# A change to a kernel

A Trainium2 kernel in raw Bass. Each change is traced through the code before it is run; then its result is given, and at the end why.

## The kernel

This version passes the check below. Parts that the changes do not touch are left out, as marked.

~~~python
from contextlib import ExitStack
import numpy as np
import concourse.bass as bass
from concourse import mybir
ALU = mybir.AluOpType
ACT = mybir.ActivationFunctionType
AX = mybir.AxisListType
F32 = mybir.dt.float32
F32R = mybir.dt.float32r
P = 128
TWO_PI = 2 * np.pi
TURN = 1 / TWO_PI
# ... lines 13 to 19 left out
def xattn_ffn(nc, x, ctx_rows, w_sim, b_sim, W_qv, b_qv, W1, b1, theta, w_real, w_imag, W2, b2, out):
    B, R, D = x.shape
    J = ctx_rows.shape[1]
    F = W1.shape[1]
    C = D // P
    RT = R // P
    FT = F // P
    CR = 112
# ... lines 28 to 34 stand in the diff
    out_rows = out.rearrange("b (t p) d -> b p t d", p=P)
    ctx_flat = ctx_rows.rearrange("b j d -> (b j) d")
    w1_dram = W1.rearrange("(c p) f -> p c f", p=P)
    w2_dram = W2.rearrange("(f p) d -> f p d", p=P)
    wqv_dram = W_qv.rearrange("(q c p) d -> q p c d", q=4, p=P)
    w2_split = nc.dram_tensor("w2_split", [FT, P, 2 * D], F32).ap()
    wq_split = nc.dram_tensor("wq_split", [C, P, 2 * D], F32).ap()
    hq_split = nc.dram_tensor("hq_split", [B * J, 2 * D], F32).ap()
    hqw_split = nc.dram_tensor("hqw_split", [B * J, 2 * D], F32).ap()
    g_split = nc.dram_tensor("g_split", [P, 2 * C, B * J], F32).ap()
    v_dram = nc.dram_tensor("v_dram", [B * J, 1], F32).ap()
    with ExitStack() as ctx:
        def sb(name, shape, dt=F32):
            return ctx.enter_context(nc.sbuf_tensor(name, shape, dt))
        def psum(name, shape):
            return ctx.enter_context(nc.psum_tensor(name, shape, F32))
        def sem(name):
            return ctx.enter_context(nc.semaphore(name))
        acc = psum("acc", [P, RT, D])
        hid = psum("hid", [P, 2, R])
        mis = psum("mis", [P, 2, 512])
        w1_sb = sb("w1_sb", [P, C, F])
        w1s = sb("w1s", [P, 2, 2, C, P], F32R)
        w2s = sb("w2s", [P, 4, 2, D], F32R)
# ... lines 59 to 61 left out
        T = sb("T", [P, 2, 2, C, R], F32R)
        X = sb("X", [P, 2, RT, D])
        xin = sb("xin", [P, 2, D])
        h2 = sb("h2", [P, 2, R])
        ph = sb("ph", [P, 2, R])
        kk = sb("kk", [P, R])
# ... lines 68 to 79 stand in the diff
        hqs = sb("hqs", [P, 2, D], F32R)
# ... lines 81 to 87 stand in the diff
        kth = sb("kth", [P, FT])
        arg = sb("arg", [P, 2, FT])
        trig = sb("trig", [P, 2, FT])
# ... lines 91 to 97 stand in the diff
        mscale = sb("mscale", [P, RT, 3])
        quarter = sb("quarter", [P, RT])
# ... lines 100 to 110 left out
        hb = sb("hb", [P, C])
        s_const = sem("s_const"); s_w1 = sem("s_w1"); s_w03 = sem("s_w03"); s_ident0 = sem("s_ident0")
# ... lines 113 to 124 stand in the diff
        act_hi = sem("act_hi"); act_lo = sem("act_lo"); ffn2_done = sem("ffn2_done")
        a_evac = sem("a_evac"); b_evac = sem("b_evac"); out_stored = sem("out_stored")
        ctx_in = sem("ctx_in"); xin_in = [sem(f"xin_in{i}") for i in range(2)]; x_in = sem("x_in")
        wq_in = [sem(f"wq_in{i}") for i in range(2)]
        st1 = sem("st1"); mo1 = sem("mo1"); rs1 = sem("rs1"); xn1 = sem("xn1"); tr1 = sem("tr1")
        t1_hi = sem("t1_hi"); t1_lo = sem("t1_lo"); sim_done = sem("sim_done"); simt_done = sem("simt_done")
        simr_done = sem("simr_done"); rmax_done = sem("rmax_done"); shift_done = sem("shift_done")
        exp_done = sem("exp_done"); rsum_done = sem("rsum_done"); rrec_done = sem("rrec_done")
        prob_done = sem("prob_done"); mbc_done = sem("mbc_done"); gmax_done = sem("gmax_done")
        ebc_done = sem("ebc_done"); erec_done = sem("erec_done"); at_done = sem("at_done")
        at_hi = sem("at_hi"); at_lo = sem("at_lo"); hqh_done = sem("hqh_done"); full_done = sem("full_done")
        hbr_done = sem("hbr_done"); hb_done = sem("hb_done")
        w0t_done = sem("w0t_done"); w0_hi = sem("w0_hi"); w0_lo = sem("w0_lo")
        prt_done = sem("prt_done"); pr_hi = sem("pr_hi"); pr_lo = sem("pr_lo")
        chunk_done = sem("chunk_done"); att_done = sem("att_done")
# ... lines 140 to 142 left out
        def need(eng, s, count):
            if isinstance(count, int) and count <= 0:
                return
            eng.wait_ge(s, count)
        def settle(eng):
            eng.wait_ge(s_ident, 1)
        def batches(eng, attention_first, body, rest):
            attention_first()
            body(0, 0, True, False)
            with eng.Fori(0, (B - 2) // 2) as i:
                body(2 * i + 1, 1, False, False)
# ... lines 154 to 159 stand in the diff
            col = lambda v: v.rearrange("(t p) -> t p", p=P)
            at = lambda k, n: tmp_w[k:k + n, 0:P]
            row = lambda v, n: v.rearrange("(a d) -> a d", a=1).to_broadcast([n, D])
            sp.dma_start(X[:, 1], wqv_dram[1]).then_inc(s_w1q_raw, 16)
            consts = [(at(0, FT), col(theta)), (at(FT, FT), col(w_real)), (at(2 * FT, FT), col(w_imag)),
                      (at(3 * FT, FT), col(b1)), (at(4 * FT, C), col(w_sim[0:D])),
                      (at(4 * FT + C, C), col(w_sim[2 * D:3 * D])),
                      (bsim[:], b_sim.rearrange("(a d) -> a d", a=1).to_broadcast([P, 1])),
# ... lines 168 to 210 stand in the diff
                sp.dma_start(w2s[:, f % 4].bitcast(F32).rearrange("p a d -> p (a d)"), w2_split[f]
                             ).then_inc(w2_in[f % 4], 16)
            def ctx_load(n):
# ... lines 214 to 220 stand in the diff
                             ).then_inc(ctx_in, 16)
            def xin_load(n, t):
                if t < 2:
                    need(sp, tr2, RT * n - 2 + t + 1)
                else:
                    sp.wait_ge(tr1, RT * n + t - 1)
                sp.dma_start(xin[:, t % 2], x_rows[bass.ds(n, 1), :, t].rearrange("b p d -> (b p) d")
                             ).then_inc(xin_in[t % 2], 16)
# ... lines 229 to 232 left out
            def wq_load(n, c):
                if c < 2:
                    need(sp, att_done, RT * n)
                else:
                    sp.wait_ge(chunk_done, (C - 1) * n + c - 1)
                sp.dma_start(wqs[:, c % 2].bitcast(F32).rearrange("p a d -> p (a d)"), wq_split[c]
                             ).then_inc(wq_in[c % 2], 16)
            def store(b, par):
                sp.wait_ge(b_evac, RT * (b + 1))
# ... lines 242 to 267 stand in the diff
                    if f == 5:
                        x_load(n, pn)
                    if f == NA - 2:
                        wq_load(n, 0)
                        wq_load(n, 1)
                    if f == NA:
# ... lines 274 to 280 left out
        def _(pe):
            def three(dst, w_hi, w_lo, m_hi, m_lo, start, stop, done=None):
                pe.matmul(dst, w_hi, m_hi, start=start, stop=False)
                pe.matmul(dst, w_hi, m_lo, start=False, stop=False)
                mm = pe.matmul(dst, w_lo, m_hi, start=False, stop=stop)
                if done is not None:
                    mm.then_inc(done, 1)
            pe.wait_ge(s_ident, 1)
# ... lines 289 to 309 stand in the diff
                need(pe, h2_done, g - 1)
                if f == 0:
                    pe.wait_ge(t2_lo, RT * (b + 1))
                w = w1s[:, f % 2]
                for c in range(C):
                    three(hid[:, f % 2], w[:, 0, c], w[:, 1, c], T[:, par, 0, c], T[:, par, 1, c],
# ... lines 316 to 330 left out
            def transpose_rows(n, t, ready, done, left):
                pe.wait_ge(ready, RT * n + t + 1)
                need(pe, *left)
                for c in range(C):
                    tr = pe.transpose(mis[:, t % 2, c * P:(c + 1) * P], xin[:, t % 2, c * P:(c + 1) * P], ident[:])
# ... lines 336 to 346 left out
            def sim_rows(n):
                pe.wait_ge(simt_done, n + 1)
                for t in range(RT):
                    tr = pe.transpose(mis[:, 1, t * J:(t + 1) * J], simt[:, t * P:(t + 1) * P], ident[0:J, 0:J])
                tr.then_inc(simr_done, 1)
            def spread_max(n):
                pe.wait_ge(rmax_done, n + 1)
                for t in range(RT):
                    tr = pe.transpose(mis[:, 0, t * P:(t + 1) * P], rmax[:, t:t + 1].to_broadcast([P, P]), ident[:])
                tr.then_inc(mbc_done, 1)
            def prob_turn(n):
                pe.wait_ge(prob_done, n + 1)
                for t in range(RT):
                    tr = pe.transpose(mis[0:J, 1, t * P:(t + 1) * P], prob[:, t], ident[:])
                tr.then_inc(at_done, 1)
            def hq_hat(n, c):
# ... lines 363 to 367 left out
                hq = hqs[0:J, :, c * P:(c + 1) * P]
# ... lines 369 to 408 left out
            def body(b, par, first, last):
                n, pn = b + 1, 1 - par
                for f in range(FT):
                    hidden(b, f, par)
                    if not last:
# ... lines 414 to 418 left out
                            tr_first(n, 3)
                        if f == 4:
# ... lines 421 to 447 stand in the diff
            batches(pe, attention_first, body, rest)
        @block.scalar
        def _(sc):
            for c in range(C):
                if c == 0:
                    sc.wait_ge(s_w1q_raw, 16)
# ... lines 454 to 474 stand in the diff
                nc.scalar.copy(w1s[:, f % 2, 0], w1_sb[:, :, f * P:(f + 1) * P]).then_inc(w1_hi, 1)
            def phase_and_hidden(b, f):
                g = FT * b + f
                sc.wait_ge(hid_done, g + 1)
                need(sc, q_done, g - 1)
                nc.scalar.activation(ph[:, f % 2], hid[:, f % 2], ACT.Identity, bias=hbias[:, f:f + 1],
                                     scale=HSCALE).then_inc(t_done, 1)
                need(sc, act_lo, g - 1)
                nc.scalar.activation(h2[:, f % 2], hid[:, f % 2], ACT.Identity, bias=b1c[:, f:f + 1],
                                     scale=1.0).then_inc(h2_done, 1)
            def relu_high(g, f):
                sc.wait_ge(q_done, g + 1)
                need(sc, ffn2_done, g - 3)
                nc.scalar.activation(act[:, f % 4, 0], h2[:, f % 2], ACT.Relu).then_inc(act_hi, 1)
            def sine(b, f):
                sc.wait_ge(r_done, FT * b + f + 1)
                nc.scalar.activation(ph[:, f % 2], ph[:, f % 2], ACT.Sin, scale=TWO_PI_BELOW).then_inc(s_done, 1)
            def turned_high(n, t, par, ready, done):
                sc.wait_ge(ready, RT * n + t + 1)
                nc.scalar.copy(T[:, par, 0, :, t * P:(t + 1) * P],
# ... lines 495 to 501 stand in the diff
                nc.scalar.activation(prob[:], prob[:], ACT.Exp).then_inc(exp_done, 1)
                sc.wait_ge(gmax_done, n + 1)
                nc.scalar.activation(e_bc[:], mis[:, 0], ACT.Exp, bias=gmax[:], scale=1.0, accum_out=esum[:]
                                     ).then_inc(ebc_done, 1)
            def prob_high(n):
                sc.wait_ge(at_done, n + 1)
                nc.scalar.copy(at_s[:, 0], mis[0:J, 1]).then_inc(at_hi, 1)
            def w0_high(n, c):
                sc.wait_ge(w0t_done, C * n + c + 1)
# ... lines 511 to 523 stand in the diff
                for t in range(RT):
                    turned_high(0, t, 0, tr2, t2_hi)
                sc.wait_ge(s_w1, 16)
                w1_high(0, 0, True)
                w1_high(1, 1, True)
            def body(b, par, first, last):
                n, pn = b + 1, 1 - par
                for f in range(FT):
# ... lines 532 to 543 left out
                    if f == 3:
                        turned_high(n, 2, pn, tr1, t1_hi)
                        turned_high(n, 3, pn, tr1, t1_hi)
                    if f == 4:
                        sim_bias(n)
                    if f == 6:
# ... lines 550 to 566 stand in the diff
                relu_high(FT * B - 1, FT - 1)
            batches(sc, attention_first, body, rest)
        @block.vector
        def _(ve):
# ... lines 571 to 575 left out
            def low(dst, value, high):
                return ve.tensor_tensor(dst, value, high.bitcast(F32), ALU.subtract)
# ... lines 578 to 593 left out
            link(ve.tensor_tensor(camp[:], trig[:, 1], wre[:], ALU.mult))
            link(ve.tensor_tensor(kth[:], trig[:, 0], wim[:], ALU.mult))
            link(ve.tensor_tensor(camp[:], camp[:], kth[:], ALU.add))
            link(ve.scalar_tensor_tensor(out=camp[:], in0=camp[:], scalar=0.1, in1=wim[:],
                                         op0=ALU.mult, op1=ALU.mult))
# ... lines 599 to 622 stand in the diff
                ve.scalar_tensor_tensor(out=h2[:, f % 2], in0=ph[:, f % 2], scalar=camp[:, f:f + 1],
                                        in1=h2[:, f % 2], op0=ALU.mult, op1=ALU.add).then_inc(q_done, 1)
            def reduce_phase(b, f):
                g = FT * b + f
                ve.wait_ge(t_done, g + 1)
                need(ve, r_done, g)
                ve.tensor_scalar(kk[:], ph[:, f % 2], ROUND, -ROUND, ALU.add, ALU.add).then_inc(k_done, 1)
                ve.wait_ge(k_done, g + 1)
                ve.tensor_tensor(ph[:, f % 2], ph[:, f % 2], kk[:], ALU.subtract).then_inc(r_done, 1)
# ... lines 632 to 636 left out
            def stats_first(n, t):
                ve.wait_ge(xin_in[t % 2], 16 * (RT // 2 * n + t // 2 + 1))
                ve.bn_stats(st[:, t], xin[:, t % 2]).then_inc(st1, 1)
            def norm_first(n, t):
                ve.wait_ge(rs1, RT // 2 * n + t // 2 + 1)
                ve.tensor_scalar(xin[:, t % 2], xin[:, t % 2], mv[:, t, 1:2], rstd[:, t:t + 1],
                                 ALU.subtract, ALU.mult).then_inc(xn1, 1)
# ... lines 644 to 654 left out
            def probabilities(n):
# ... lines 656 to 662 left out
                ve.tensor_tensor(prob[:], prob[:], rrec[:].unsqueeze(2).to_broadcast([P, RT, J]), ALU.mult
# ... lines 664 to 666 left out
            def prob_low(n):
                ve.wait_ge(at_hi, n + 1)
# ... lines 669 to 677 stand in the diff
                ve.wait_ge(erec_done, n + 1)
                ve.tensor_scalar(hb[:], hb_raw[:], erec[:], None, ALU.mult).then_inc(hb_done, 1)
            def w0_chunk(n, c):
                if c == 0:
                    ve.wait_ge(hb_done, n + 1)
                need(ve, w0_lo, C * n + c)
                ve.scalar_tensor_tensor(out=tmp_w[:], in0=w3_sb[:, c], scalar=hb[:, c:c + 1], in1=w0_sb[:, c],
                                        op0=ALU.mult, op1=ALU.add).then_inc(w0t_done, 1)
            def w0_low(n, c):
                ve.wait_ge(w0_hi, C * n + c + 1)
# ... lines 688 to 704 stand in the diff
                w0_chunk(n, c)
                pr_chunk(n, c)
                w0_low(n, c)
                pr_low_(n, c)
            def evacuate(par, t, done):
                ve.tensor_tensor(X[:, par, t], X[:, par, t], acc[:, t], ALU.add).then_inc(done, 1)
# ... lines 711 to 715 left out
            def stats_second(n, par):
                for t in range(RT):
                    ve.wait_ge(x2_done, RT * n + t + 1)
                    ve.bn_stats(st[:, t], X[:, par, t]).then_inc(st2, 1)
            def norm_second(n, par, t):
                ve.wait_ge(rs2, n + 1)
                if t >= 2:
                    ve.wait_ge(tr2, RT * n + t - 1)
                ve.tensor_scalar(xin[:, t % 2], X[:, par, t], mv[:, t, 1:2], rstd[:, t:t + 1],
                                 ALU.subtract, ALU.mult).then_inc(xn2, 1)
# ... lines 726 to 730 left out
            def add_last_part(b, par, whole):
                ve.wait_ge(ffn2_done, FT * (b + 1))
                if whole:
                    ve.wait_ge(xb2_done, b + 1)
                else:
                    ve.wait_ge(a_evac, RT * (b + 1))
                for t in range(RT):
                    evacuate(par, t, b_evac)
# ... lines 739 to 759 left out
            def body(b, par, first, last):
                n, pn = b + 1, 1 - par
                for f in range(FT):
# ... lines 763 to 789 stand in the diff
                    if f == 5:
                        row_max(n)
                    if f == 6:
# ... lines 793 to 816 stand in the diff
                g = FT * B - 1
                sine_term(g, FT - 1)
                relu_low(g, FT - 1)
                add_last_part(B - 1, (B - 1) % 2, True)
            batches(ve, attention_first, body, rest)
        @block.gpsimd
        def _(po):
            po.memset(ident[:], 0.0).then_inc(s_ident0, 1)
            po.memset(mhalf[:], -0.5).then_inc(s_mhalf, 1)
            po.memset(eps_t[:], EPS).then_inc(s_mhalf, 1)
            po.memset(quarter[:], 0.25).then_inc(s_mhalf, 1)
            po.memset(mscale[:, :, 0:2], 0.5).then_inc(s_mhalf, 1)
            po.memset(mscale[:, :, 2:3], 1.0 / D).then_inc(s_mhalf, 1)
# ... lines 830 to 838 stand in the diff
                po.wait_ge(w1_hi, g + 1)
                po.tensor_tensor(w1s[:, f % 2, 1], w1_sb[:, :, f * P:(f + 1) * P], w1s[:, f % 2, 0].bitcast(F32),
                                 ALU.subtract).then_inc(w1_lo, 1)
            def moments(t0, t1, stats_done, stats_count, step, count, done):
                po.wait_ge(stats_done, stats_count)
                halves = st[:, t0:t1].rearrange("p t (h k) -> p t h k", h=2)
                po.tensor_tensor(mv[:, t0:t1], halves[:, :, 0], halves[:, :, 1], ALU.add).then_inc(step, 1)
                po.tensor_tensor(dev[:, t0:t1], halves[:, :, 0, 1], halves[:, :, 1, 1], ALU.subtract).then_inc(step, 1)
                po.wait_ge(step, count - 3)
# ... lines 848 to 850 left out
                po.tensor_tensor(dev[:, t0:t1], dev[:, t0:t1], quarter[:, t0:t1], ALU.mult).then_inc(step, 1)
                po.wait_ge(step, count)
                po.tensor_tensor(vareps[:, t0:t1], mv[:, t0:t1, 2], dev[:, t0:t1], ALU.add).then_inc(step, 1)
                po.wait_ge(step, count + 1)
                po.tensor_tensor(vareps[:, t0:t1], vareps[:, t0:t1], eps_t[:, t0:t1], ALU.add).then_inc(step, 1)
                po.wait_ge(step, count + 2)
                po.tensor_tensor(rstd[:, t0:t1], vareps[:, t0:t1], mhalf[:, t0:t1], ALU.pow).then_inc(done, 1)
            def deviation_first(n, half):
# ... lines 859 to 873 stand in the diff
                po.tensor_tensor(X[:, par], X[:, par], bqv_bc[:].unsqueeze(1).to_broadcast([P, RT, D]), ALU.add
                                 ).then_inc(xb_done, 1)
            def add_b2(n, par):
                po.wait_ge(xn2, RT * (n + 1))
                po.tensor_tensor(X[:, par], X[:, par], b2_bc[:].unsqueeze(1).to_broadcast([P, RT, D]), ALU.add
                                 ).then_inc(xb2_done, 1)
            def attention_first():
# ... lines 881 to 890 stand in the diff
                w1_low(0, 0)
                w1_low(1, 1)
            def body(b, par, first, last):
# ... lines 894 to 918 stand in the diff
                        add_b2(n, pn)
            batches(po, attention_first, body, lambda: None)
# ... lines 921 to 938 left out
~~~

## The check

Each version is built for the chip and then run in the instruction-level simulator with its race detector on. The run must end, and the outputs must be finite and agree with the reference within bounds. A version can fail by a data race, a semaphore race, a deadlock, NaN or inf, wrong values, a read of memory that it has not written, or a refusal by the build. The simulator fills memory that was never written with NaN and refuses most reads of bytes that still belong to an earlier tile.

## Change 1, to the kernel above

~~~diff
--- before.py
+++ after.py
@@ -28,7 +28,7 @@
     CN = B * J // CR
     NV = 4 * FT + 2 * C
     LAG = 3
-    NA = 9
+    NA = 10
     HSCALE = float(0.1 * TURN)
     assert R == 512 and D == 512 and CN * CR == B * J and FT % 4 == 0 and B % 2 == 0
     x_rows = x.rearrange("b (t p) d -> b p t d", p=P)
@@ -68,12 +68,11 @@
         act = sb("act", [P, 4, 2, R], F32R)
         prs = sb("prs", [P, 2, 2, R], F32R)
         w0s = sb("w0s", [P, 2, 2, D], F32R)
-        full = sb("full", [P, R])
+        full = sb("full", [P, C, R])
         tmp_w = sb("tmp_w", [P, D])
-        tmp_p = sb("tmp_p", [P, R])
         bqv_bc = sb("bqv_bc", [P, D])
         b2_bc = sb("b2_bc", [P, D])
-        simt = sb("simt", [J, R])
+        simt = tmp_w[0:J]
         prob = sb("prob", [P, RT, J])
         at_s = sb("at_s", [J, 2, R], F32R)
         e_bc = sb("e_bc", [P, R])
@@ -81,7 +80,7 @@
         hqw = sb("hqw", [P, 2, D], F32R)
         gs = sb("gs", [P, 2 * C, J], F32R)
         ident = sb("ident", [P, P])
-        vj = sb("vj", [P, 1])
+        vj = sb("vj", [P, 2])
         cols = sb("cols", [P, NV])
         phase, wre, wim, b1c = (cols[:, k * FT:(k + 1) * FT] for k in range(4))
         w1c, w3c = (cols[:, 4 * FT + k * C:4 * FT + (k + 1) * C] for k in range(2))
@@ -91,7 +90,7 @@
         hbias = sb("hbias", [P, FT])
         camp = sb("camp", [P, FT])
         bsim = sb("bsim", [P, 1])
-        vraw = sb("vraw", [P, 1])
+        vraw = sb("vraw", [P, 2])
         st = sb("st", [P, RT, 6])
         mv = sb("mv", [P, RT, 3])
         dev = sb("dev", [P, RT])
@@ -113,12 +112,12 @@
         s_ident = sem("s_ident"); s_chain = sem("s_chain"); s_args = sem("s_args"); s_trig = sem("s_trig")
         s_consts = sem("s_consts"); s_mhalf = sem("s_mhalf"); s_cols = sem("s_cols"); s_w1q_raw = sem("s_w1q_raw")
         s_w1q_hi = sem("s_w1q_hi"); s_w1q_lo = sem("s_w1q_lo")
-        c_raw = sem("c_raw"); c_hqhi = sem("c_hqhi"); c_hqlo = sem("c_hqlo"); c_vr = sem("c_vr"); c_v = sem("c_v")
-        c_stored = sem("c_stored"); c_tr = sem("c_tr"); c_thi = sem("c_thi"); c_tlo = sem("c_tlo")
+        c_raw = [sem(f"c_raw{i}") for i in range(2)]; c_hqhi = sem("c_hqhi"); c_hqlo = sem("c_hqlo"); c_vr = sem("c_vr"); c_v = sem("c_v")
+        c_stored = [sem(f"c_stored{i}") for i in range(2)]; c_tr = sem("c_tr"); c_thi = sem("c_thi"); c_tlo = sem("c_tlo")
         c_g = sem("c_g"); c_ghi = sem("c_ghi"); c_glo = sem("c_glo"); c_mm = sem("c_mm")
         c_whi = sem("c_whi"); c_wlo = sem("c_wlo")
-        r_raw = [sem(f"r_raw{i}") for i in range(2)]; r_hi = sem("r_hi"); r_lo = sem("r_lo")
-        r_stored = [sem(f"r_stored{i}") for i in range(2)]
+        r_raw = [sem(f"r_raw{i}") for i in range(4)]; r_hi = sem("r_hi"); r_lo = sem("r_lo")
+        r_stored = [sem(f"r_stored{i}") for i in range(4)]
         w1_hi = sem("w1_hi"); w1_lo = sem("w1_lo"); w2_in = [sem(f"w2_in{i}") for i in range(4)]
         hid_done = sem("hid_done"); t_done = sem("t_done"); h2_done = sem("h2_done"); k_done = sem("k_done")
         r_done = sem("r_done"); s_done = sem("s_done"); q_done = sem("q_done")
@@ -154,6 +153,19 @@
                 body(2 * i + 2, 0, False, False)
             body(B - 1, (B - 1) % 2, False, True)
             rest()
+        def context_steps(eng, step):
+            step(0, 0, 0, False)
+            step(1, 0, 1, False)
+            with eng.Fori(1, CN // 2) as i:
+                step(2 * i, i, 0, False)
+                step(2 * i + 1, i, 1, False)
+            step(CN - 1, CN // 2, 0, True)
+        c_rows = [X[0:CR, 0, q] for q in range(2)]
+        c_split = [hqs[0:CR], prs[0:CR, 0]]
+        c_turned = [act[:, 2 * q, :, 0:C * CR] for q in range(2)]
+        c_gfull = [ph[:, q, 0:C * CR] for q in range(2)]
+        c_gsplit = [act[:, 2 * q + 1, :, 0:C * CR] for q in range(2)]
+        c_product = [hqw[0:CR], prs[0:CR, 1]]
         block = ctx.enter_context(nc.Block())
         @block.sync
         def _(sp):
@@ -168,43 +180,46 @@
                       (e_bc[:], row(w_sim[D:2 * D], P)), (bqv_bc[:], row(b_qv, P)), (b2_bc[:], row(b2, P))]
             for dst, src in consts:
                 sp.dma_start(dst, src).then_inc(s_const, 16)
-            with sp.Fori(0, CN) as i:
-                need(sp, c_hqlo, i)
-                need(sp, c_vr, i)
-                need(sp, c_tr, i)
-                sp.dma_start(X[0:CR, 0, 0], ctx_flat[bass.ds(i * CR, CR), :]).then_inc(c_raw, 16)
-                sp.wait_ge(c_hqlo, i + 1)
-                sp.dma_start(hq_split[bass.ds(i * CR, CR), :],
-                             hqs[0:CR].bitcast(F32).rearrange("p a d -> p (a d)")).then_inc(c_stored, 16)
+            def rows_in(s, q):
+                if not (isinstance(s, int) and s < 2):
+                    need(sp, c_hqlo, s - 1)
+                    need(sp, c_vr, s - 1)
+                    need(sp, c_tr, s - 1)
+                sp.dma_start(c_rows[q], ctx_flat[bass.ds(s * CR, CR), :]).then_inc(c_raw[q], 16)
+            def rows_step(s, i, q, last):
+                if not last:
+                    rows_in(s + 1, 1 - q)
+                rows = bass.ds(s * CR, CR)
+                sp.wait_ge(c_hqlo, s + 1)
+                sp.dma_start(hq_split[rows, :], c_split[q].bitcast(F32).rearrange("p a d -> p (a d)")
+                             ).then_inc(c_stored[q], 16)
                 settle(sp)
-                sp.wait_ge(c_v, i + 1)
-                sp.dma_start(v_dram[bass.ds(i * CR, CR), :], vj[0:CR]).then_inc(c_stored, 16)
-                sp.wait_ge(c_glo, i + 1)
+                sp.wait_ge(c_v, s + 1)
+                sp.dma_start(v_dram[rows, :], vj[0:CR, q:q + 1]).then_inc(c_stored[q], 16)
+                sp.wait_ge(c_glo, s + 1)
                 for a in range(2):
-                    sp.dma_start(g_split[:, a * C:(a + 1) * C, bass.ds(i * CR, CR)],
-                                 act[:, 1, a, 0:C * CR].bitcast(F32).rearrange("p (c j) -> p c j", c=C)
-                                 ).then_inc(c_stored, 16)
-                sp.wait_ge(c_wlo, i + 1)
-                sp.dma_start(hqw_split[bass.ds(i * CR, CR), :],
-                             hqw[0:CR].bitcast(F32).rearrange("p a d -> p (a d)")).then_inc(c_stored, 16)
+                    sp.dma_start(g_split[:, a * C:(a + 1) * C, rows],
+                                 c_gsplit[q][:, a].bitcast(F32).rearrange("p (c j) -> p c j", c=C)
+                                 ).then_inc(c_stored[q], 16)
+                sp.wait_ge(c_wlo, s + 1)
+                sp.dma_start(hqw_split[rows, :], c_product[q].bitcast(F32).rearrange("p a d -> p (a d)")
+                             ).then_inc(c_stored[q], 16)
+            rows_in(0, 0)
+            context_steps(sp, rows_step)
             sp.dma_start(w0_sb[:], wqv_dram[0]).then_inc(s_w03, 16)
             sp.dma_start(w3_sb[:], wqv_dram[3]).then_inc(s_w03, 16)
-            sp.dma_start(w1_sb[:], w1_dram).then_inc(s_w1, 16)
-            def weight_in(k, src):
-                need(sp, r_lo, k - 1)
-                sp.dma_start(X[:, 0, 2 + k % 2], src).then_inc(r_raw[k % 2], 16)
-            def weight_out(k, dst):
+            def weight_in(k):
+                if k < 4:
+                    sp.wait_ge(s_w1q_lo, C)
+                else:
+                    sp.wait_ge(r_lo, k - 3)
+                sp.dma_start(X[:, 1, k % 4], wqv_dram[2, :, k] if k < C else w2_dram[k - C]
+                             ).then_inc(r_raw[k % 4], 16)
+            def weight_out(k):
                 sp.wait_ge(r_lo, k + 1)
-                sp.dma_start(dst, w2s[:, k % 2].bitcast(F32).rearrange("p a d -> p (a d)")
-                             ).then_inc(r_stored[k % 2], 16)
-            for k in range(C + FT + 1):
-                if k < C + FT:
-                    weight_in(k, wqv_dram[2, :, k] if k < C else w2_dram[k - C])
-                if k >= 1:
-                    weight_out(k - 1, wq_split[k - 1] if k - 1 < C else w2_split[k - 1 - C])
-            sp.wait_ge(c_stored, 16 * 5 * CN)
-            for a in range(2):
-                sp.wait_ge(r_stored[a], 16 * (C + FT) // 2)
+                sp.dma_start(wq_split[k] if k < C else w2_split[k - C],
+                             w2s[:, k % 4].bitcast(F32).rearrange("p a d -> p (a d)")
+                             ).then_inc(r_stored[k % 4], 16)
             def w2_load(b, f):
                 g = FT * b + f
                 need(sp, ffn2_done, g - 3)
@@ -214,7 +229,7 @@
                 need(sp, att_done, RT * n)
                 rows = bass.ds(n * J, J)
                 sp.dma_start(gs[:].bitcast(F32), g_split[:, :, rows]).then_inc(ctx_in, 16)
-                sp.dma_start(vj[0:J], v_dram[rows, :]).then_inc(ctx_in, 16)
+                sp.dma_start(vj[0:J, 0:1], v_dram[rows, :]).then_inc(ctx_in, 16)
                 sp.dma_start(hqs[0:J].bitcast(F32).rearrange("p a d -> p (a d)"), hq_split[rows, :]
                              ).then_inc(ctx_in, 16)
                 sp.dma_start(hqw[0:J].bitcast(F32).rearrange("p a d -> p (a d)"), hqw_split[rows, :]
@@ -242,26 +257,43 @@
                 sp.dma_start(out_rows[bass.ds(b, 1)].rearrange("b p t d -> (b p) t d"), X[:, par]
                              ).then_inc(out_stored, 16)
             def attention_first():
-                ctx_load(0)
                 xin_load(0, 0)
                 xin_load(0, 1)
+                for q in range(2):
+                    sp.wait_ge(c_stored[q], 16 * 5 * ((CN + 1 - q) // 2))
+                ctx_load(0)
                 x_load(0, 0)
+                for k in range(4):
+                    weight_in(k)
                 xin_load(0, 2)
                 xin_load(0, 3)
-                for c in range(C):
+                for k in range(C + FT):
+                    weight_out(k)
+                    if k + 4 < C + FT:
+                        weight_in(k + 4)
+                    if k == 7:
+                        for c in range(2):
+                            sp.wait_ge(r_stored[c], 16)
+                            wq_load(0, c)
+                sp.dma_start(w1_sb[:], w1_dram).then_inc(s_w1, 16)
+                for c in range(2, C):
+                    sp.wait_ge(r_stored[c], 16)
                     wq_load(0, c)
+                for a in range(4):
+                    sp.wait_ge(r_stored[a], 16 * (C + FT) // 4)
             def body(b, par, first, last):
                 n, pn = b + 1, 1 - par
                 for f in range(FT):
+                    if f == 0 and not last:
+                        xin_load(n, 0)
+                        xin_load(n, 1)
                     w2_load(b, f)
+                    if f == 0 and not last:
+                        ctx_load(n)
                     if f == 3 and not first:
                         store(b - 1, pn)
                     if last:
                         continue
-                    if f == 0:
-                        xin_load(n, 0)
-                        xin_load(n, 1)
-                        ctx_load(n)
                     if f == 1:
                         xin_load(n, 2)
                         xin_load(n, 3)
@@ -289,21 +321,24 @@
             pe.wait_ge(s_const, 160)
             pe.transpose(hid[:, 0, 0:NV], tmp_w[0:NV, 0:P], ident[0:NV, 0:NV]).then_inc(s_cols, 1)
             pe.wait_ge(s_w1q_lo, C)
-            with pe.Fori(0, CN) as i:
-                pe.wait_ge(c_raw, 16 * i + 16)
-                need(pe, c_tlo, i)
-                need(pe, c_g, C * i)
+            def turn_and_multiply(s, i, q, last):
+                pe.wait_ge(c_raw[q], 16 * i + 16)
+                if not (isinstance(s, int) and s < 2):
+                    need(pe, c_tlo, s - 1)
+                    need(pe, c_g, C * (s - 1))
                 for c in range(C):
-                    tr = pe.transpose(mis[:, 0, c * CR:(c + 1) * CR], X[0:CR, 0, 0, c * P:(c + 1) * P],
+                    tr = pe.transpose(mis[:, q, c * CR:(c + 1) * CR], c_rows[q][:, c * P:(c + 1) * P],
                                       ident[0:CR, 0:CR])
                 tr.then_inc(c_tr, 1)
-                pe.wait_ge(c_tlo, i + 1)
-                need(pe, c_wlo, i)
+                pe.wait_ge(c_tlo, s + 1)
+                if not (isinstance(s, int) and s < 2):
+                    need(pe, c_wlo, s - 1)
                 for c in range(C):
-                    hq = act[:, 0, :, c * CR:(c + 1) * CR]
+                    hq = c_turned[q][:, :, c * CR:(c + 1) * CR]
                     w = T[:, 0, :, c]
-                    three(mis[0:CR, 1], hq[:, 0], hq[:, 1], w[:, 0], w[:, 1], c == 0, c == C - 1,
+                    three(hid[0:CR, q], hq[:, 0], hq[:, 1], w[:, 0], w[:, 1], c == 0, c == C - 1,
                           c_mm if c == C - 1 else None)
+            context_steps(pe, turn_and_multiply)
             def hidden(b, f, par):
                 g = FT * b + f
                 pe.wait_ge(w1_lo, g + 1)
@@ -421,27 +456,27 @@
                             sim(n, pn)
                         if f == 5:
                             sim_rows(n)
-                        if f == 6:
-                            spread_max(n)
                         if f == 7:
                             prob_turn(n)
-                        if f == 8:
+                        if f == NA - 1:
                             hq_hat(n, 0)
                         if f == NA:
                             products(n, pn, False)
                             continue
                         if f == NA + 1:
                             second(b, NA - LAG, False)
-                        if f == NA + 4:
+                        if f == NA + 3:
                             tr_second(n, 0)
                             tr_second(n, 1)
-                        if f == NA + 5:
+                        if f == NA + 4:
                             tr_second(n, 2)
                             tr_second(n, 3)
                     if f >= LAG:
                         second(b, f - LAG, last)
                     elif not first:
                         second(b - 1, FT + f - LAG, False)
+                    if f == 5 and not last:
+                        spread_max(n)
             def rest():
                 for f in range(FT - LAG, FT):
                     second(B - 1, f, True)
@@ -454,21 +489,27 @@
                 nc.scalar.copy(T[:, 0, 0, c], X[:, 1, c]).then_inc(s_w1q_hi, 1)
             sc.wait_ge(s_args, 1)
             nc.scalar.activation(trig[:], arg[:], ACT.Sin).then_inc(s_trig, 1)
-            with sc.Fori(0, CN) as i:
-                sc.wait_ge(c_raw, 16 * i + 16)
-                need(sc, c_stored, 80 * i)
-                nc.scalar.copy(hqs[0:CR, 0], X[0:CR, 0, 0]).then_inc(c_hqhi, 1)
-                sc.wait_ge(c_tr, i + 1)
-                need(sc, c_mm, i)
-                nc.scalar.copy(act[:, 0, 0, 0:C * CR], mis[:, 0, 0:C * CR]).then_inc(c_thi, 1)
-                sc.wait_ge(c_g, C * i + C)
-                nc.scalar.copy(act[:, 1, 0, 0:C * CR], kk[:, 0:C * CR]).then_inc(c_ghi, 1)
-                sc.wait_ge(c_mm, i + 1)
-                nc.scalar.copy(hqw[0:CR, 0], mis[0:CR, 1]).then_inc(c_whi, 1)
-            for k in range(C + FT):
-                sc.wait_ge(r_raw[k % 2], 16 * (k // 2 + 1))
-                need(sc, r_stored[k % 2], 16 * (k // 2))
-                nc.scalar.copy(w2s[:, k % 2, 0], X[:, 0, 2 + k % 2]).then_inc(r_hi, 1)
+            def high_parts(s, i, q, last):
+                sc.wait_ge(c_raw[q], 16 * i + 16)
+                need(sc, c_stored[q], 80 * i)
+                nc.scalar.copy(c_split[q][:, 0], c_rows[q]).then_inc(c_hqhi, 1)
+                sc.wait_ge(c_tr, s + 1)
+                need(sc, c_mm, s - 1)
+                nc.scalar.copy(c_turned[q][:, 0], mis[:, q, 0:C * CR]).then_inc(c_thi, 1)
+                need(sc, c_glo, s - 1)
+                for c in range(2):
+                    nc.scalar.activation(c_gfull[q][:, c * CR:(c + 1) * CR], mis[:, q, c * CR:(c + 1) * CR],
+                                         ACT.Identity, bias=w1c[:, c:c + 1], scale=w3c[:, c:c + 1]
+                                         ).then_inc(c_g, 1)
+                sc.wait_ge(c_g, C * s + C)
+                nc.scalar.copy(c_gsplit[q][:, 0], c_gfull[q]).then_inc(c_ghi, 1)
+                sc.wait_ge(c_mm, s + 1)
+                nc.scalar.copy(c_product[q][:, 0], hid[0:CR, q]).then_inc(c_whi, 1)
+            context_steps(sc, high_parts)
+            def weight_high(k):
+                sc.wait_ge(r_raw[k % 4], 16 * (k // 4 + 1))
+                need(sc, r_stored[k % 4], 16 * (k // 4))
+                nc.scalar.copy(w2s[:, k % 4, 0], X[:, 1, k % 4]).then_inc(r_hi, 1)
             def w1_high(g, f, fresh):
                 if not fresh:
                     sc.wait_ge(hid_done, g - 1)
@@ -495,7 +536,7 @@
                                mis[:, t % 2].rearrange("p (c r) -> p c r", c=C)).then_inc(done, 1)
             def sim_bias(n):
                 sc.wait_ge(sim_done, n + 1)
-                nc.scalar.activation(simt[:], mis[0:J, 0], ACT.Identity, bias=vj[0:J], scale=1.0
+                nc.scalar.activation(simt[:], mis[0:J, 0], ACT.Identity, bias=vj[0:J, 0:1], scale=1.0
                                      ).then_inc(simt_done, 1)
             def exponentials(n):
                 sc.wait_ge(shift_done, n + 1)
@@ -511,13 +552,21 @@
                 nc.scalar.copy(w0s[:, c % 2, 0], tmp_w[:]).then_inc(w0_hi, 1)
             def pr_high(n, c):
                 sc.wait_ge(prt_done, C * n + c + 1)
-                nc.scalar.copy(prs[:, c % 2, 0], tmp_p[:]).then_inc(pr_hi, 1)
+                nc.scalar.copy(prs[:, c % 2, 0], full[:, c]).then_inc(pr_hi, 1)
             def attention_first():
                 for t in range(RT):
                     turned_high(0, t, 0, tr1, t1_hi)
+                    weight_high(2 * t)
+                    weight_high(2 * t + 1)
                 sim_bias(0)
+                for k in range(8, 12):
+                    weight_high(k)
                 exponentials(0)
+                for k in range(12, 16):
+                    weight_high(k)
                 prob_high(0)
+                for k in range(16, C + FT):
+                    weight_high(k)
                 for c in range(C):
                     w0_high(0, c)
                     pr_high(0, c)
@@ -550,17 +599,17 @@
                         exponentials(n)
                     if f == 7:
                         prob_high(n)
-                    if f == 8:
+                    if f == NA - 1:
                         w0_high(n, 0)
                         pr_high(n, 0)
                     if f == NA:
                         for c in range(1, C):
                             w0_high(n, c)
                             pr_high(n, c)
-                    if f == NA + 4:
+                    if f == NA + 3:
                         turned_high(n, 0, pn, tr2, t2_hi)
                         turned_high(n, 1, pn, tr2, t2_hi)
-                    if f == NA + 5:
+                    if f == NA + 4:
                         turned_high(n, 2, pn, tr2, t2_hi)
                         turned_high(n, 3, pn, tr2, t2_hi)
             def rest():
@@ -599,24 +648,25 @@
             for c in range(C):
                 ve.wait_ge(s_w1q_hi, c + 1)
                 low(T[:, 0, 1, c], X[:, 1, c], T[:, 0, 0, c]).then_inc(s_w1q_lo, 1)
-            with ve.Fori(0, CN) as i:
-                ve.wait_ge(c_raw, 16 * i + 16)
-                need(ve, c_stored, 80 * i)
-                ve.tensor_tensor_reduce(out=tmp_w[0:CR], in0=X[0:CR, 0, 0], in1=e_bc[0:CR], scale=1.0, scalar=0.0,
-                                        op0=ALU.mult, op1=ALU.add, accum_out=vraw[0:CR]).then_inc(c_vr, 1)
-                ve.wait_ge(c_hqhi, i + 1)
-                low(hqs[0:CR, 1], X[0:CR, 0, 0], hqs[0:CR, 0]).then_inc(c_hqlo, 1)
-                ve.wait_ge(c_vr, i + 1)
-                ve.tensor_tensor(vj[0:CR], vraw[0:CR], bsim[0:CR], ALU.add).then_inc(c_v, 1)
-                ve.wait_ge(c_thi, i + 1)
-                low(act[:, 0, 1, 0:C * CR], mis[:, 0, 0:C * CR], act[:, 0, 0, 0:C * CR]).then_inc(c_tlo, 1)
-                for c in range(C):
-                    ve.tensor_scalar(kk[:, c * CR:(c + 1) * CR], mis[:, 0, c * CR:(c + 1) * CR], w3c[:, c:c + 1],
-                                     w1c[:, c:c + 1], ALU.mult, ALU.add).then_inc(c_g, 1)
-                ve.wait_ge(c_ghi, i + 1)
-                low(act[:, 1, 1, 0:C * CR], kk[:, 0:C * CR], act[:, 1, 0, 0:C * CR]).then_inc(c_glo, 1)
-                ve.wait_ge(c_whi, i + 1)
-                low(hqw[0:CR, 1], mis[0:CR, 1], hqw[0:CR, 0]).then_inc(c_wlo, 1)
+            def low_parts(s, i, q, last):
+                ve.wait_ge(c_raw[q], 16 * i + 16)
+                need(ve, c_stored[q], 80 * i)
+                need(ve, c_vr, s)
+                ve.tensor_tensor_reduce(out=tmp_w[0:CR], in0=c_rows[q], in1=e_bc[0:CR], scale=1.0, scalar=0.0,
+                                        op0=ALU.mult, op1=ALU.add, accum_out=vraw[0:CR, q:q + 1]
+                                        ).then_inc(c_vr, 1)
+                ve.wait_ge(c_g, C * s + 2)
+                low(c_turned[q][:, 1], mis[:, q, 0:C * CR], c_turned[q][:, 0]).then_inc(c_tlo, 1)
+                ve.wait_ge(c_vr, s + 1)
+                ve.tensor_tensor(vj[0:CR, q:q + 1], vraw[0:CR, q:q + 1], bsim[0:CR], ALU.add).then_inc(c_v, 1)
+                for c in range(2, C):
+                    ve.tensor_scalar(c_gfull[q][:, c * CR:(c + 1) * CR], mis[:, q, c * CR:(c + 1) * CR],
+                                     w3c[:, c:c + 1], w1c[:, c:c + 1], ALU.mult, ALU.add).then_inc(c_g, 1)
+                ve.wait_ge(c_ghi, s + 1)
+                low(c_gsplit[q][:, 1], c_gfull[q], c_gsplit[q][:, 0]).then_inc(c_glo, 1)
+                ve.wait_ge(c_whi, s + 1)
+                low(c_product[q][:, 1], hid[0:CR, q], c_product[q][:, 0]).then_inc(c_wlo, 1)
+            context_steps(ve, low_parts)
             ve.wait_ge(s_w03, 32)
             def sine_term(g, f):
                 ve.wait_ge(s_done, g + 1)
@@ -669,9 +719,9 @@
                 low(at_s[:, 1], mis[0:J, 1], at_s[:, 0]).then_inc(at_lo, 1)
             def row_mean(n):
                 for c in range(C):
-                    ve.wait_ge(full_done, 2 * C * n + c + 1)
-                    need(ve, pr_lo if c == 0 else hbr_done, C * n + c)
-                    ve.tensor_tensor_reduce(out=tmp_p[:], in0=full[:], in1=e_bc[:], scale=1.0, scalar=0.0,
+                    ve.wait_ge(full_done, C * n + c + 1)
+                    need(ve, w0_lo if c == 0 else hbr_done, C * n + c)
+                    ve.tensor_tensor_reduce(out=tmp_w[:], in0=full[:, c], in1=e_bc[:], scale=1.0, scalar=0.0,
                                             op0=ALU.mult, op1=ALU.add, accum_out=hb_raw[:, c:c + 1]
                                             ).then_inc(hbr_done, 1)
                 ve.wait_ge(hbr_done, C * (n + 1))
@@ -688,17 +738,10 @@
                 low(w0s[:, c % 2, 1], tmp_w[:], w0s[:, c % 2, 0]).then_inc(w0_lo, 1)
             def pr_chunk(n, c):
                 ve.wait_ge(hqh_done, C * n + c + 1)
-                ve.wait_ge(full_done, 2 * C * n + C + c + 1)
-                if c >= 2:
-                    ve.wait_ge(chunk_done, (C - 1) * n + c - 1)
-                if c == 0:
-                    ve.wait_ge(hbr_done, C * (n + 1))
-                else:
-                    ve.wait_ge(pr_lo, C * n + c)
-                ve.tensor_tensor(tmp_p[:], mis[:, c % 2], full[:], ALU.mult).then_inc(prt_done, 1)
+                ve.tensor_tensor(full[:, c], mis[:, c % 2], full[:, c], ALU.mult).then_inc(prt_done, 1)
             def pr_low_(n, c):
                 ve.wait_ge(pr_hi, C * n + c + 1)
-                low(prs[:, c % 2, 1], tmp_p[:], prs[:, c % 2, 0]).then_inc(pr_lo, 1)
+                low(prs[:, c % 2, 1], full[:, c], prs[:, c % 2, 0]).then_inc(pr_lo, 1)
             def chunk(n, c):
                 if c >= 2:
                     ve.wait_ge(chunk_done, (C - 1) * n + c - 1)
@@ -763,27 +806,37 @@
                     g = FT * b + f
                     if f == NA and not last:
                         add_first_part(b, par)
+                    if f == 3 and not first:
+                        add_last_part(b - 1, pn, False)
+                    if f == 0 and not last:
+                        stats_first(n, 0)
+                        stats_first(n, 1)
+                    if f == 1 and not last:
+                        norm_first(n, 0)
+                        norm_first(n, 1)
+                    if f == 3 and not last:
+                        norm_first(n, 2)
+                        norm_first(n, 3)
+                    if f == NA + 1 and not last:
+                        stats_second(n, pn)
+                    if f == NA + 3 and not last:
+                        norm_second(n, pn, 0)
+                        norm_second(n, pn, 1)
+                    if f == NA + 4 and not last:
+                        norm_second(n, pn, 2)
+                        norm_second(n, pn, 3)
                     reduce_phase(b, f)
                     if f > 0 or not first:
                         sine_term(g - 1, (f - 1) % FT)
                         relu_low(g - 1, (f - 1) % FT)
-                    if f == 3 and not first:
-                        add_last_part(b - 1, pn, False)
                     if last:
                         continue
-                    if f == 0:
-                        stats_first(n, 0)
-                        stats_first(n, 1)
-                        norm_first(n, 0)
-                        norm_first(n, 1)
                     if f == 1:
                         turned_low(n, 0, pn, t1_hi, t1_lo)
                         turned_low(n, 1, pn, t1_hi, t1_lo)
                     if f == 2:
                         stats_first(n, 2)
                         stats_first(n, 3)
-                        norm_first(n, 2)
-                        norm_first(n, 3)
                     if f == 3:
                         turned_low(n, 2, pn, t1_hi, t1_lo)
                         turned_low(n, 3, pn, t1_hi, t1_lo)
@@ -793,24 +846,18 @@
                         probabilities(n)
                     if f == 7:
                         prob_low(n)
+                    if f == NA - 2:
                         row_mean(n)
-                    if f == 8:
+                    if f == NA - 1:
                         chunk(n, 0)
                     if f == NA:
                         for c in range(1, C):
                             chunk(n, c)
                         add_attention(n, pn)
-                    if f == NA + 1:
-                        stats_second(n, pn)
                     if f == NA + 3:
-                        norm_second(n, pn, 0)
-                        norm_second(n, pn, 1)
-                    if f == NA + 4:
                         turned_low(n, 0, pn, t2_hi, t2_lo)
                         turned_low(n, 1, pn, t2_hi, t2_lo)
-                        norm_second(n, pn, 2)
-                        norm_second(n, pn, 3)
-                    if f == NA + 5:
+                    if f == NA + 4:
                         turned_low(n, 2, pn, t2_hi, t2_lo)
                         turned_low(n, 3, pn, t2_hi, t2_lo)
             def rest():
@@ -830,9 +877,14 @@
             po.wait_ge(s_ident0, 1)
             po.affine_select(out=ident[:], in_=ident[:], compare_op=ALU.not_equal, fill=1.0, base=0,
                              pattern=[[-1, P]], channel_multiplier=1).then_inc(s_ident, 1)
-            for k in range(C + FT):
+            def rows_low(s, i, q, last):
+                po.wait_ge(c_hqhi, s + 1)
+                po.tensor_tensor(c_split[q][:, 1], c_rows[q], c_split[q][:, 0].bitcast(F32), ALU.subtract
+                                 ).then_inc(c_hqlo, 1)
+            context_steps(po, rows_low)
+            def weight_low(k):
                 po.wait_ge(r_hi, k + 1)
-                po.tensor_tensor(w2s[:, k % 2, 1], X[:, 0, 2 + k % 2], w2s[:, k % 2, 0].bitcast(F32), ALU.subtract
+                po.tensor_tensor(w2s[:, k % 4, 1], X[:, 1, k % 4], w2s[:, k % 4, 0].bitcast(F32), ALU.subtract
                                  ).then_inc(r_lo, 1)
             po.wait_ge(s_mhalf, 5)
             def w1_low(g, f):
@@ -859,15 +911,11 @@
                 moments(2 * half, 2 * half + 2, st1, RT * n + 2 * half + 2, mo1, 7 * (2 * n + half) + 5, rs1)
             def deviation_second(n):
                 moments(0, RT, st2, RT * (n + 1), mo2, 7 * n + 5, rs2)
-            def whole(n, k, c, par):
-                if k == 0:
-                    need(po, prt_done, C * n)
+            def whole(n, c, par):
+                if c == 0:
+                    need(po, pr_lo, C * n)
                     po.wait_ge(t1_lo, RT * (n + 1))
-                elif k <= C:
-                    po.wait_ge(hbr_done, C * n + k)
-                else:
-                    po.wait_ge(prt_done, C * n + k - C)
-                po.tensor_tensor(full[:], T[:, par, 0, c].bitcast(F32), T[:, par, 1, c].bitcast(F32), ALU.add
+                po.tensor_tensor(full[:, c], T[:, par, 0, c].bitcast(F32), T[:, par, 1, c].bitcast(F32), ALU.add
                                  ).then_inc(full_done, 1)
             def add_bqv(n, par):
                 po.wait_ge(x_in, 16 * (n + 1))
@@ -881,10 +929,15 @@
                 po.wait_ge(s_const, 160)
                 deviation_first(0, 0)
                 deviation_first(0, 1)
-                for k in range(2 * C):
-                    whole(0, k, k % C, 0)
-                    if k == C:
-                        add_bqv(0, 0)
+                for k in range(8):
+                    weight_low(k)
+                for c in range(C):
+                    whole(0, c, 0)
+                for k in range(8, 16):
+                    weight_low(k)
+                add_bqv(0, 0)
+                for k in range(16, C + FT):
+                    weight_low(k)
                 deviation_second(0)
                 add_b2(0, 0)
                 po.wait_ge(s_w1, 16)
@@ -894,25 +947,19 @@
                 n, pn = b + 1, 1 - par
                 for f in range(FT):
                     g = FT * b + f
+                    if f == 0 and not last:
+                        deviation_first(n, 0)
                     if f < FT - 2 or not last:
                         w1_low(g + 2, (f + 2) % FT)
                     if last:
                         continue
-                    if f == 0:
-                        deviation_first(n, 0)
                     if f == 2:
                         deviation_first(n, 1)
-                    if f == 6:
-                        whole(n, 0, 0, pn)
-                    if f == 7:
-                        for k in range(1, C):
-                            whole(n, k, k, pn)
-                    if f == 8:
-                        whole(n, C, 0, pn)
+                    if f in (4, 5):
+                        for c in range(2):
+                            whole(n, 2 * (f - 4) + c, pn)
+                    if f == NA - 3:
                         add_bqv(n, pn)
-                    if f == NA:
-                        for k in range(C + 1, 2 * C):
-                            whole(n, k, k - C, pn)
                     if f == NA + 1:
                         deviation_second(n)
                     if f == NA + 4:
~~~

### Trace

1. The hunks in order.
- `NA` 9 → 10.
- `full` becomes `[P, C, R]`, `tmp_p` goes, `simt = tmp_w[0:J]`, `vj` and `vraw` get two columns.
- `c_raw`, `c_stored` become pairs; `r_raw`, `r_stored` become fours.
- `context_steps` and two-slot views over `X`, `hqs`, `prs`, `act`, `ph`, `hqw`.
- Sync: context stores by parity, weight splitting through `X[:, 1, k % 4]` and four `w2s` slots, moved into `attention_first`.
- PE: banks `mis[:, q]` and `hid[:, q]` in the context loop; `spread_max` moves to the end of f = 5; `tr_second` one f earlier relative to `NA`.
- Scalar: context, two of four `c_g` parts, weights interleaved.
- Vector: context, `row_mean` and `pr_chunk` over `full[:, c]`, norms moved before `reduce_phase`.
- Gpsimd: `rows_low`, `weight_low`, `whole` once per chunk.

2. Space. With C = 4 and taking FT = 16, `full` grows 6144 B and `tmp_p` and `simt` give back 4096 B: net 2048 B plus 16. Estimating the unseen `w0_sb`, `w3_sb`, `wqs` as 24 KiB, the large tiles come to 202 KiB; `prob` and `gs` take 48·J B (3696 at J = 77), `ident` 512 B, small tiles about 1.2 KiB. That is near 207.3 KiB against about 208 KiB. It fits, narrowly; J and F are not printed, so some risk stays.

3. Context trip count. `context_steps` runs 0, 1, then 2i, 2i+1 for i in 1..CN//2-1, then CN-1 with q = 0. This covers each step once only for odd CN. With J = 77, B = 16, CN = 11: steps 0..10. The final wait `16 * 5 * ((CN + 1 - q) // 2)` gives 480 and 400, matching six and five steps of five DMAs. CN itself is not printed; oddness cannot be confirmed.

4. Row loads. Step 0 issues `rows_in(1, 1)`; step 1 issues `rows_in(2, 0)`, needing `c_hqlo`, `c_vr`, `c_tr` at 1, so step 0's readers on Pool, Vector and PE are done, and Scalar's through `c_hqhi`. In the middle, `rows_in(s)` needs s-1. Every waiter on `c_raw[q]` at 16i+16 has passed before the next load of that slot, so no foreign increment can meet it.

5. `c_g` now comes from two engines. Can `ve.wait_ge(c_g, C * s + 2)` be met wrongly? Vector's two increments of step s stand behind this wait, and Scalar passed `c_g >= 4(s-1)+4` before step s. Values 4s+1 and 4s+2 are therefore Scalar's only. Scalar's 4s+4 needs all four. PE's `C * (s - 1)` means all through s-2. Clean.

6. The wait on `c_thi` is gone. Does `low(c_turned[q][:, 1], ...)` see the high copy? The copy precedes both Scalar activations, whose completions are awaited. The Trainium skill's PSUM page states the Scalar queue is strict FIFO, though that alone is about the queue. The later increments fire on completion, and completion within a FIFO datapath follows; a detector demanding a direct wait would object. Small risk. The same wait keeps Vector off bank `mis[:, q]` until Scalar's three reads end; Scalar's next bank access is `hid[:, q]` or `mis[:, 1 - q]`.

7. Reuse at distance two. `c_turned[q]`: `need(sc, c_mm, s - 1)` covers matmul s-2. `c_gfull[q]`: `c_glo` s-1 covers Vector's read, and Vector's columns 2, 3 follow its `c_g` wait, on activations that Scalar issued after that `c_glo` wait. `c_gsplit`, `c_split`, `c_product`, `vj`: `c_stored[q] >= 80 * i`. `mis[:, q]`: `c_tlo` s-1 and `c_g` 4(s-1). `hid[:, q]`: `c_wlo` s-1. `tmp_w[0:CR]` rewritten: `need(ve, c_vr, s)`. All close.

8. New operands. `scale=w3c[:, c:c + 1]` is a per-partition pointer, which the ScalarE page allows. `cols` is read by Scalar after `s_args`, produced late in Vector's setup chain. Pool operands in `rows_low`, `weight_low` and `whole` are all SBUF.

9. Weight pipeline. `weight_in(0..3)` waits `s_w1q_lo` = C, the last reader of raw `X[:, 1]`. `weight_in(4)` waits `r_lo` 1, slot 0's last reader. `weight_high(4)` needs `r_stored[0] >= 16` and `r_raw[0] >= 32`. k = 19 uses slot 3: `r_raw[3] >= 80`, `r_stored[3] >= 64`. Final wait 16·20//4 = 80, five per slot. `wq_split[c]` is read after `r_stored[c] >= 16`; the DMA k = c+4 cannot begin before that increment, since Scalar waits it.

10. Startup cycle? Sync's `xin_load(0, 2)` needs only `tr1` 1. `weight_out(0)` needs Pool, which first finishes `deviation_first(0, 1)` on rows already requested. `weight_high(4)` comes after `turned_high(0, 2)`, which needs none of the weights. Pool's `whole` needs `t1_lo` 4; Scalar's first four turns precede `weight_high(8)`. `weight_high(12)` waits for `exponentials(0)`, and Vector's printed softmax waits name no weight. `wq_load(0, 2)` comes after `weight_out(19)`, whose Scalar part precedes `w0_high(0, 0)`. `x_load(0, 0)` precedes, so `add_bqv` gets its rows. No cycle in printed lines; Vector's `attention_first` is left out.

11. `ctx_load(0)` overwrites `hqs`, `hqw`, `vj` only after both `c_stored` totals, which also order the DRAM reads. After the context loop, `prs` is first written after `prt_done`, hence `hqh_done`, hence the loaded context.

12. `simt` in `tmp_w`. `sim_bias(n)` writes at f = 4. The last user is `w0_low(n-1, 3)`; Vector's later `t1_lo` feeds PE's `sim`, whose `sim_done` Scalar waits. Next overwriter is `row_mean` at f = 8, after `row_max` at f = 5, which consumes `sim_rows`. `w0_chunk(n, 0)` waits `hb_done`. Safe.

13. `full[:, c]`. Pool writes after `pr_lo >= C * n`, so every product and its high and low reads are over. `row_mean` waits `C * n + c + 1`. `pr_chunk` then rewrites in place; Pool does not touch it until `pr_lo`. The removed `chunk_done` wait remains in `chunk`, guarding `prs` through `prt_done`. `tmp_w` in `row_mean` is guarded by `w0_lo`, then `hbr_done`.

14. `spread_max` at the end of f = 5. PE has issued hidden 5 and `second(b, 2)` before waiting `rmax_done`; Vector reaches `row_max` with `r_done`, `s_done`, `simr_done` obtainable. `mis[:, 0]` was freed by `simt_done`.

15. Moved Vector work. At f = 3 `add_last_part(b - 1)` needs `ffn2_done` FT·b: PE's last such `second` is at f = 2, fed by `relu_low` at f = 0. `norm_first(n, 2)` waits `rs1` from Pool at f = 2, fed by `stats_first` at f = 2. At f = 13 `norm_second(n, 0)` waits `rs2` from Pool at f = 11; at f = 14 t = 2 waits `tr2` from PE at f = 13. `add_b2` at f = 14 is inside FT = 16.

16. `NA` = 10: with products replacing one `second`, seven seconds precede. `relu_high(10)` wants `ffn2_done` 7 within the batch, which is met. `w2_load(b, 10)` wants 7, also met.

17. No fault follows from the printed lines. The riskiest new access is Vector's read of `c_turned[q][:, 0]`, closed by `ve.wait_ge(c_g, C * s + 2)` with in-order Scalar completion; next are the odd CN and the narrow SBUF margin. The forecast is a pass, with a race the likeliest alternative.

Verdict before the run: it passes the check (chance of passing: 80 in 100).

### Result

The version passed the check.

## Why change 1 passed

A near version failed with a data race:

~~~text
PsumBankConflict: PSUM bank conflict (core 0): DVE READ(mis) and the earlier Activation READ(mis) both use PSUM bank 6, partitions 0-31, and nothing orders them: the earlier instruction is Activation instruction #9 and engine DVE is only synchronized with Activation instructions through #7.
Prior Instruction I-3657 : ACT Activation out=[dt.float32@ph_set+112:[[1024, 128], [1, 112]]] in=[dt.float32@mis_set+112:[[1024, 128], [1, 112]], dt.float32@cols_set+65:[[72, 128], [1, 1]], dt.float32@cols_set+69:[[72, 128], [1, 1]], 0] func=ActivationFunctionType.Identity  update:S[c_g]++1
[cut]
~~~

From that version to this one:

~~~diff
--- before.py
+++ after.py
@@ -656,8 +656,8 @@
                                         op0=ALU.mult, op1=ALU.add, accum_out=vraw[0:CR, q:q + 1]
                                         ).then_inc(c_vr, 1)
-                ve.wait_ge(c_thi, s + 1)
+                ve.wait_ge(c_g, C * s + 2)
                 low(c_turned[q][:, 1], mis[:, q, 0:C * CR], c_turned[q][:, 0]).then_inc(c_tlo, 1)
+                ve.wait_ge(c_vr, s + 1)
                 ve.tensor_tensor(vj[0:CR, q:q + 1], vraw[0:CR, q:q + 1], bsim[0:CR], ALU.add).then_inc(c_v, 1)
-                ve.wait_ge(c_g, C * s + 2)
                 for c in range(2, C):
                     ve.tensor_scalar(c_gfull[q][:, c * CR:(c + 1) * CR], mis[:, q, c * CR:(c + 1) * CR],
~~~

The pass depends on when Vector may first read `mis[:, q]`. Scalar now reads that bank three times per step: the copy that signals `c_thi`, then two `ACT.Identity` activations that signal `c_g`. Vector's `low(c_turned[q][:, 1], mis[:, q, 0:C * CR], ...)` reads it as well. `ve.wait_ge(c_g, C * s + 2)` now precedes that read. Scalar reached 4s by its own wait in the previous step, and Vector's two increments of step s come later, so the value means that both activations have completed.

The near version waited there only for `c_thi`, and for `c_g` after the `vj` addition. Its message names a DVE read and an Activation read of `mis`, bank 6, partitions 0-31. The prior instruction, with output `ph_set+112` and update `c_g`, is the second activation (c = 1, q = 0). DVE was synchronized only through #7, likely the `c_thi` copy.

The deciding rule is in the message and on the PSUM page of the Trainium skill: two engines may not use one bank and quadrant at once, reads against reads included. In the kernel before the change Vector did all four scalings, so the `c_thi` wait covered Scalar's only read of `mis[:, 0]` in the loop; its other read of `mis`, `mis[0:CR, 1]`, was of the other bank and came before `c_whi`. The near version also lacked `ve.wait_ge(c_vr, s + 1)`; no message shows an effect of that.

On a chip. No chip run of this version is shown, and a pass in the simulator leaves that open.

The trace in hindsight. The forecast was right. Step 6 decided it: the `c_g` wait "keeps Vector off bank `mis[:, q]` until Scalar's three reads end", which is what the near version's message confirms; step 5 supplied the count. Step 2 is false in "net 2048 B plus 16": `vj` and `vraw` each grow by one fp32, 8 B together before any padding. The result settles the space doubt and, for this checker, step 6's doubt about dropping the direct `c_thi` wait. Step 2 estimated unseen tiles, step 3 guessed J, B and CN, and steps 8 and 10 leaned on left-out Vector lines. FT = 16 agrees with the message's `cols_set+65` and row of 72.

To carry over. When part of the work on a PSUM bank moves to a second engine, check that the other engine's first access to the bank waits for the last of the moved reads, even where both only read. If both engines increment the awaited semaphore, recount whose increments can make up the value.
